# A change to a kernel

A Trainium2 kernel in Tile for eight cores. Each change is traced through the code before it is run; then its result is given, and at the end why.

## The inputs

From the reference program:

~~~python
kernel_name = 'mk_seq_preln_d1_jaxref_r8_046dd5'
~~~

The reference program's inputs, by name, type and shape, before any split over the cores:

~~~text
L0_attn_hidden_states: bfloat16 [8, 512, 256]
L0_attn_q_w: bfloat16 [2048, 256]
L0_attn_q_b: bfloat16 [2048]
L0_attn_k_w: bfloat16 [2048, 256]
L0_attn_k_b: bfloat16 [2048]
L0_attn_v_w: bfloat16 [2048, 256]
L0_attn_v_b: bfloat16 [2048]
L0_attn_a_w: bfloat16 [16, 256]
L0_attn_a_b: bfloat16 [16]
L0_attn_b_w: bfloat16 [16, 256]
L0_attn_b_b: bfloat16 [16]
L0_attn_og_w: bfloat16 [2048, 256]
L0_attn_o_w: bfloat16 [256, 2048]
L0_attn_o_b: bfloat16 [256]
L0_ffn_w_fc: bfloat16 [640, 256]
L0_ffn_w_proj: bfloat16 [256, 640]
~~~

## The kernel

This version passes the check below.

~~~python
import concourse.bass as bass
import concourse.tile as tile
from concourse import mybir
from concourse.masks import make_identity
F32 = mybir.dt.float32
BF16 = mybir.dt.bfloat16
AF = mybir.ActivationFunctionType
ALU = mybir.AluOpType
NH, D, H, L = 16, 128, 256, 512
NT = L // 128
HF = 640
NF = HF // 128
BLOCKS = [(0, 2), (2, 2)]
LN_EPS = 1e-5
NORM_EPS2 = float(D) * 1e-24
def input_shard_spec():
    return {"L0_attn_hidden_states": (("core_a", "core_b", "hbm"), None, None)}
def kernel(tc, ins, outs):
    nc = tc.nc
    x_d = ins["L0_attn_hidden_states"][0]
    out_d = outs[0]
    import contextlib
    with contextlib.ExitStack() as es:
        cst = es.enter_context(tc.sbuf_pool(name="cst", bufs=1))
        wk = es.enter_context(tc.sbuf_pool(name="wk", bufs=4))
        ps = es.enter_context(tc.psum_pool(name="ps", bufs=6))
        psy = es.enter_context(tc.psum_pool(name="psy", bufs=2))
        dr = es.enter_context(tc.tile_pool(name="dr", bufs=1, space=bass.MemoryType.DRAM))
        def mm(shape, dtype=F32, name="mm"):
            return ps.tile(shape, dtype, tag="mm", name=name)
        xt = cst.tile([128, NT, H], BF16, name="xt")
        nc.sync.dma_start(out=xt[:], in_=x_d.rearrange("(t p) f -> p t f", p=128))
        qkb_row = cst.tile([32, D], BF16, name="qkb_row")
        nc.scalar.dma_start(out=qkb_row[0:16, :], in_=ins["L0_attn_q_b"][:].rearrange("(h d) -> h d", d=D))
        nc.scalar.dma_start(out=qkb_row[16:32, :], in_=ins["L0_attn_k_b"][:].rearrange("(h d) -> h d", d=D))
        vb = cst.tile([128, NH * D], BF16, name="vb")
        nc.scalar.dma_start(out=vb[:], in_=ins["L0_attn_v_b"][:].partition_broadcast(128))
        ob = cst.tile([128, H], BF16, name="ob")
        nc.scalar.dma_start(out=ob[:], in_=ins["L0_attn_o_b"][:].partition_broadcast(128))
        bb = cst.tile([128, NH], BF16, name="bb")
        nc.scalar.dma_start(out=bb[:], in_=ins["L0_attn_b_b"][:].partition_broadcast(128))
        wT = {}
        for nm in ("q", "k", "v", "og"):
            wT[nm] = cst.tile([128, 2, NH * D], BF16, name=f"w{nm}T")
        bwT = cst.tile([128, 2, NH], BF16, name="bwT")
        owT = cst.tile([128, NH, H], BF16, name="owT")
        fcT = cst.tile([128, 2, HF], BF16, name="fcT")
        pjT = cst.tile([128, NF, H], BF16, name="pjT")
        def wload(nm, g):
            sl = slice(g * 512, (g + 1) * 512)
            nc.sync.dma_start_transpose(out=wT[nm][:, :, sl], in_=ins[f"L0_attn_{nm}_w"][sl, :])
        for g in range(4):
            wload("q", g)
            wload("k", g)
        nc.sync.dma_start_transpose(out=bwT[:], in_=ins["L0_attn_b_w"][:, :])
        for g in range(4):
            wload("v", g)
            wload("og", g)
            if g == 0:
                nc.sync.dma_start_transpose(out=owT[:], in_=ins["L0_attn_o_w"][:, :])
        nc.sync.dma_start_transpose(out=fcT[:], in_=ins["L0_ffn_w_fc"][:, :])
        nc.sync.dma_start_transpose(out=pjT[:], in_=ins["L0_ffn_w_proj"][:, :])
        ident = cst.tile([128, 128], BF16, name="ident")
        make_identity(nc, ident[:])
        ones_c = cst.tile([128, 1], BF16, name="ones_c")
        nc.vector.memset(ones_c[:], 1.0)
        ones_f = cst.tile([128, 128], F32, name="ones_f")
        nc.vector.memset(ones_f[:], 1.0)
        eps_t = cst.tile([128, 1], F32, name="eps_t")
        nc.vector.memset(eps_t[:], LN_EPS)
        mask = cst.tile([128, 128], BF16, name="mask")
        nc.gpsimd.memset(mask[:], 1.0)
        nc.gpsimd.affine_select(out=mask[:], in_=mask[:], compare_op=ALU.is_ge, fill=0.0, base=0,
                                pattern=[[1, 128]], channel_multiplier=-1)
        nc.gpsimd.memset(mask[0:64, 64:128], 0.0)
        wz = cst.tile([128, 512], BF16, name="wz")
        nc.vector.memset(wz[:], 0.0)
        wps = mm([128, 512], name="warm")
        for _ in range(11):
            nc.tensor.matmul(wps[:], lhsT=wz[:, 0:128], rhs=wz[:], start=True, stop=True)
        def rsqrt_newton(v, n):
            I32 = mybir.dt.int32
            w = wk.tile([128, n], F32, name="nw")
            nc.vector.tensor_scalar(w[:], v, LN_EPS, None, ALU.add)
            y = wk.tile([128, n], F32, name="ny")
            ti = wk.tile([128, n], I32, name="nt")
            nc.vector.tensor_scalar(ti[:], w[:].bitcast(I32), 1, None, ALU.arith_shift_right)
            nc.vector.tensor_scalar(y[:].bitcast(I32), ti[:], -1.0, 1597463007.0, ALU.mult, ALU.add)
            a = wk.tile([128, n], F32, name="na")
            for _ in range(3):
                nc.vector.tensor_tensor(a[:], y[:], y[:], ALU.mult)
                nc.vector.scalar_tensor_tensor(a[:], a[:], -0.5, w[:], ALU.mult, ALU.mult)
                nc.vector.scalar_tensor_tensor(y[:], a[:], 1.5, y[:], ALU.add, ALU.mult)
            return y
        def layernorm_T(src, tiles, dstT, nm, newton=False):
            n = len(tiles)
            mv = wk.tile([128, n, 2], F32, name=f"mv{nm}")
            rs = wk.tile([128, n], F32, name=f"rs{nm}")
            nb = wk.tile([128, n], F32, name=f"nb{nm}")
            for i, t in enumerate(tiles):
                st = wk.tile([128, 6], F32, name=f"st{nm}")
                nc.vector.bn_stats(out=st[:], in_=src(t))
                nc.vector.bn_aggr(out=mv[:, i, :], in_=st[:])
                if not newton:
                    nc.scalar.activation(rs[:, i:i + 1], mv[:, i, 1:2], AF.Sqrt, bias=eps_t[:])
                    nc.vector.reciprocal(rs[:, i:i + 1], rs[:, i:i + 1])
            if newton:
                rs = rsqrt_newton(mv[:, :, 1], n)
            for i, t in enumerate(tiles):
                hs = wk.tile([128, H], BF16, name=f"hs{nm}")
                if i % 2 == 0:
                    nc.vector.tensor_scalar(hs[:], src(t), mv[:, i, 0:1], rs[:, i:i + 1], ALU.subtract, ALU.mult)
                else:
                    nc.vector.scalar_tensor_tensor(nb[:, i:i + 1], mv[:, i, 0:1], -1.0, rs[:, i:i + 1],
                                                   ALU.mult, ALU.mult)
                    nc.scalar.activation(hs[:], src(t), AF.Identity, scale=rs[:, i:i + 1], bias=nb[:, i:i + 1])
                tp = mm([128, 2, 128], BF16, name=f"tp{nm}")
                for kb in range(2):
                    nc.tensor.transpose(tp[:, kb, :], hs[:, kb * 128:(kb + 1) * 128], ident[:])
                dst = dstT[:, :, t * 128:(t + 1) * 128]
                if i % 2 == 0:
                    nc.scalar.copy(dst, tp[:])
                else:
                    nc.vector.tensor_copy(dst, tp[:])
        hsT = cst.tile([128, 2, L], BF16, name="hsT")
        layernorm_T(lambda t: xt[:, t, :], list(range(NT)), hsT, "1")
        bps = mm([128, 32], BF16, name="bps")
        nc.tensor.transpose(bps[:], qkb_row[:], ident[0:32, 0:32])
        qkb = cst.tile([128, 32], F32, name="qkb")
        nc.vector.tensor_copy(qkb[:], bps[:])
        qT = cst.tile([128, NH, L], BF16, name="qT")
        kT = cst.tile([128, NH, L], BF16, name="kT")
        ssq = psy.tile([128, 4, 2, 4, NT], F32, name="ssq", tag="y")
        rn = cst.tile([128, 4, 2, 4, NT], F32, name="rn")
        rqd = dr.tile([64, 128], BF16, name="rqd")
        rqbc = cst.tile([128, NH * L], BF16, name="rqbc")
        def qk_head(h):
            for j, (nm, dst) in enumerate((("q", qT), ("k", kT))):
                p = mm([128, L], name="qk")
                for kb in range(2):
                    nc.tensor.matmul(p[:], lhsT=wT[nm][:, kb, h * D:(h + 1) * D], rhs=hsT[:, kb, :],
                                     start=kb == 0, stop=kb == 1)
                bias = qkb[:, j * 16 + h:j * 16 + h + 1]
                if j == 1 and h % 3 == 2:
                    nc.vector.tensor_scalar(dst[:, h, :], p[:], bias, None, ALU.add)
                else:
                    nc.scalar.activation(dst[:, h, :], p[:], AF.Identity, bias=bias)
                sq = wk.tile([128, L], BF16, name=f"sq{j}")
                eng = nc.gpsimd if j == 0 else nc.vector
                eng.tensor_tensor(sq[:], dst[:, h, :], dst[:, h, :], ALU.mult)
                for t in range(NT):
                    nc.tensor.matmul(ssq[:, h // 4, j, h % 4, t:t + 1], lhsT=sq[:, t * 128:(t + 1) * 128],
                                     rhs=ones_c[:], start=True, stop=True)
        def norms(g):
            r = rn[:, g, :, :, :].rearrange("p a h t -> p (a h t)")
            nc.vector.tensor_scalar(r, ssq[:, g, :, :, :].rearrange("p a h t -> p (a h t)"), NORM_EPS2, None, ALU.max)
            nc.scalar.activation(r, r, AF.Sqrt)
            nc.vector.reciprocal(r, r)
            rqb = wk.tile([128, 16], BF16, name="rqb")
            nc.vector.tensor_copy(rqb[:], rn[:, g, 0, :, :].rearrange("p h t -> p (h t)"))
            rqp = mm([16, 128], BF16, name="rqp")
            nc.tensor.transpose(rqp[:], rqb[:], ident[:])
            rqs = wk.tile([16, 128], BF16, name="rqs")
            nc.vector.tensor_copy(rqs[:], rqp[:])
            nc.sync.dma_start(out=rqd[g * 16:(g + 1) * 16, :], in_=rqs[:])
            sl = slice(g * 4 * L, (g + 1) * 4 * L)
            src = rqd[g * 16:(g + 1) * 16, :].rearrange("a b -> (a b)")
            nc.sync.dma_start(out=rqbc[:, sl], in_=src.partition_broadcast(128))
        for g in range(4):
            for h in range(g * 4, g * 4 + 4):
                qk_head(h)
            norms(g)
        bp = mm([128, NT, NH], name="bp")
        for t in range(NT):
            for kb in range(2):
                nc.tensor.matmul(bp[:, t, :], lhsT=hsT[:, kb, t * 128:(t + 1) * 128], rhs=bwT[:, kb, :],
                                 start=kb == 0, stop=kb == 1)
        bz = cst.tile([128, NT, NH], F32, name="bz")
        nc.vector.tensor_tensor(bz[:], bp[:], bb[:].unsqueeze(1).to_broadcast([128, NT, NH]), ALU.add)
        beta = cst.tile([128, NH, NT], F32, name="beta")
        nc.scalar.activation(beta[:].rearrange("p h t -> p t h"), bz[:], AF.Softplus)
        rkb = cst.tile([128, NH, NT], F32, name="rkb")
        for g in range(4):
            nc.vector.tensor_tensor(rkb[:, g * 4:(g + 1) * 4, :], rn[:, g, 1, :, :], beta[:, g * 4:(g + 1) * 4, :],
                                    ALU.mult)
        def ternarize(w, nm):
            wf = w[:].rearrange("p a b -> p (a b)")
            n = wf.shape[1]
            a = cst.tile([128, 1], F32, name=f"ab{nm}")
            nc.vector.tensor_reduce(a[:], wf, mybir.AxisListType.X, ALU.add, apply_absolute_value=True)
            p = mm([128, 1], name=f"abp{nm}")
            nc.tensor.matmul(p[:], lhsT=ones_f[:], rhs=a[:], start=True, stop=True)
            m = cst.tile([128, 1], F32, name=f"mean{nm}")
            nc.vector.tensor_scalar(m[:], p[:], 1.0 / (n * 128), 1e-5, ALU.mult, ALU.max)
            th = cst.tile([128, 2], F32, name=f"th{nm}")
            nc.vector.tensor_scalar(th[:, 0:1], m[:], 0.7, None, ALU.mult)
            nc.vector.tensor_scalar(th[:, 1:2], m[:], -0.7, None, ALU.mult)
            lo = cst.tile([128, n], BF16, name=f"lo{nm}")
            nc.vector.tensor_scalar(lo[:], wf, th[:, 1:2], None, ALU.is_lt)
            nc.vector.scalar_tensor_tensor(wf, wf, th[:, 0:1], lo[:], ALU.is_gt, ALU.subtract)
            return m
        m1 = ternarize(fcT, "fc")
        m2 = ternarize(pjT, "pj")
        fsc = cst.tile([128, 1], F32, name="fsc")
        nc.vector.tensor_tensor(fsc[:], m1[:], m1[:], ALU.mult)
        nc.vector.tensor_tensor(fsc[:], fsc[:], m2[:], ALU.mult)
        xo = cst.tile([128, NT, H], F32, name="xo")
        nc.gpsimd.tensor_tensor(xo[:], xt[:], ob[:].unsqueeze(1).to_broadcast([128, NT, H]), ALU.add)
        fin = cst.tile([128, NT, H], BF16, name="fin")
        hs2T = cst.tile([128, 2, L], BF16, name="hs2T")
        x1 = cst.tile([128, NT, H], F32, name="x1")
        def block(t0, nt):
            N = nt * 128
            ts = slice(t0 * 128, t0 * 128 + N)
            y = psy.tile([128, nt, H], F32, name="y", tag="y")
            vs = {}
            for g in range(4):
                for t in range(t0, t0 + nt):
                    p = mm([128, 512], name="v")
                    for kb in range(2):
                        nc.tensor.matmul(p[:], lhsT=hsT[:, kb, t * 128:(t + 1) * 128],
                                         rhs=wT["v"][:, kb, g * 512:(g + 1) * 512], start=kb == 0, stop=kb == 1)
                    v = wk.tile([128, 512], BF16, name="v_sb", bufs=6)
                    nc.vector.tensor_tensor(v[:], p[:], vb[:, g * 512:(g + 1) * 512], ALU.add)
                    vs[g, t] = v
                for h in range(g * 4, g * 4 + 4):
                    gp = mm([128, N], name="g")
                    for kb in range(2):
                        nc.tensor.matmul(gp[:], lhsT=wT["og"][:, kb, h * D:(h + 1) * D], rhs=hsT[:, kb, ts],
                                         start=kb == 0, stop=kb == 1)
                    gs = wk.tile([128, N], BF16, name="gs")
                    nc.scalar.activation(gs[:], gp[:], AF.Silu)
                    gr = wk.tile([128, N], BF16, name="gr")
                    nc.gpsimd.tensor_tensor(gr[:], gs[:], rqbc[:, h * L + t0 * 128:h * L + t0 * 128 + N], ALU.mult)
                    sp = mm([128, nt, 128], name="s")
                    sc = wk.tile([128, nt, 128], BF16, name="sc")
                    pt = wk.tile([128, nt, 128], BF16, name="pt")
                    for i in range(nt):
                        t = t0 + i
                        tsl = slice(t * 128, (t + 1) * 128)
                        nc.tensor.matmul(sp[:, i, :], lhsT=kT[:, h, tsl], rhs=qT[:, h, tsl], start=True, stop=True)
                    for i in range(nt):
                        t = t0 + i
                        nc.scalar.activation(sc[:, i, :], sp[:, i, :], AF.Copy, scale=rkb[:, h, t:t + 1])
                    nc.vector.tensor_tensor(pt[:], sc[:], mask[:].unsqueeze(1).to_broadcast([128, nt, 128]), ALU.mult)
                    op = mm([128, N], name="o")
                    for i in range(nt):
                        nc.tensor.matmul(op[:, i * 128:(i + 1) * 128], lhsT=vs[g, t0 + i][:, (h % 4) * D:(h % 4 + 1) * D],
                                         rhs=pt[:, i, :], start=True, stop=True)
                    go = wk.tile([128, N], BF16, name="go")
                    nc.vector.tensor_tensor(go[:], op[:], gr[:], ALU.mult)
                    for i in range(nt):
                        nc.tensor.matmul(y[:, i, :], lhsT=go[:, i * 128:(i + 1) * 128], rhs=owT[:, h, :],
                                         start=h == 0 and i == 0, stop=h == NH - 1, skip_group_check=True)
            nc.vector.tensor_tensor(x1[:, t0:t0 + nt, :], y[:], xo[:, t0:t0 + nt, :], ALU.add)
            tiles = list(range(t0, t0 + nt))
            layernorm_T(lambda t: x1[:, t, :], tiles, hs2T, "2", newton=t0 + nt < NT)
            f = wk.tile([128, NF, N], BF16, name="f", bufs=2)
            for c in range(NF):
                fp = mm([128, N], name="fc")
                for kb in range(2):
                    nc.tensor.matmul(fp[:], lhsT=fcT[:, kb, c * 128:(c + 1) * 128], rhs=hs2T[:, kb, ts],
                                     start=kb == 0, stop=kb == 1)
                r = wk.tile([128, N], BF16, name="r")
                nc.scalar.activation(r[:], fp[:], AF.Relu)
                nc.vector.tensor_tensor(f[:, c, :], r[:], r[:], ALU.mult)
            for i, t in enumerate(tiles):
                pp = mm([128, H], name="pj")
                for c in range(NF):
                    nc.tensor.matmul(pp[:], lhsT=f[:, c, i * 128:(i + 1) * 128], rhs=pjT[:, c, :],
                                     start=c == 0, stop=c == NF - 1)
                nc.vector.scalar_tensor_tensor(fin[:, t, :], pp[:], fsc[:], x1[:, t, :], ALU.mult, ALU.add)
        for t0, nt in BLOCKS:
            block(t0, nt)
        every = cst.tile([128, 8, NT * H], BF16, name="every")
        with tc.collective(replica_groups=[list(range(8))], shared_outs=[every[:]], sems=1) as cc:
            (recv,) = cc.sems
            cc.remote_dma_broadcast_einops(every[:], fin[:].rearrange("p t f -> p (t f)"), remote_sem=recv,
                                           repeat="R p f -> S p R f")
            cc.wait_inc(recv, 16, acquire=[every[:]])
        for r in range(8):
            eng = nc.sync if r % 2 == 0 else nc.scalar
            eng.dma_start(out=out_d[r].rearrange("(t p) f -> p t f", p=128),
                          in_=every[:, r, :].rearrange("p (t f) -> p t f", t=NT))
~~~

## The check

Each version is built for the chip and then run in the instruction-level simulator with its race detector on. The run must end, and the outputs must be finite and agree with the reference within bounds. A version can fail by a data race, a semaphore race, a deadlock, NaN or inf, wrong values, a read of memory that it has not written, or a refusal by the build. The simulator fills memory that was never written with NaN and refuses most reads of bytes that still belong to an earlier tile. Tile gives a tile its slot at its first write; tiles of one tag take their slots in the order in which the code first writes them, while other ready work may be reordered; a deadlock over slots is found when the kernel is built.

## Change 1, to the kernel above

~~~diff
--- before.py
+++ after.py
@@ -28,6 +28,8 @@
         dr = es.enter_context(tc.tile_pool(name="dr", bufs=1, space=bass.MemoryType.DRAM))
         def mm(shape, dtype=F32, name="mm"):
             return ps.tile(shape, dtype, tag="mm", name=name)
+        ET = mybir.EngineType
+        es.enter_context(tc.manual_schedule(engines={ET.PE, ET.Activation, ET.DVE, ET.Pool}))
         xt = cst.tile([128, NT, H], BF16, name="xt")
         nc.sync.dma_start(out=xt[:], in_=x_d.rearrange("(t p) f -> p t f", p=128))
         qkb_row = cst.tile([32, D], BF16, name="qkb_row")
@@ -53,13 +55,13 @@
             wload("q", g)
             wload("k", g)
         nc.sync.dma_start_transpose(out=bwT[:], in_=ins["L0_attn_b_w"][:, :])
+        nc.sync.dma_start_transpose(out=fcT[:], in_=ins["L0_ffn_w_fc"][:, :])
+        nc.sync.dma_start_transpose(out=pjT[:], in_=ins["L0_ffn_w_proj"][:, :])
         for g in range(4):
             wload("v", g)
             wload("og", g)
             if g == 0:
                 nc.sync.dma_start_transpose(out=owT[:], in_=ins["L0_attn_o_w"][:, :])
-        nc.sync.dma_start_transpose(out=fcT[:], in_=ins["L0_ffn_w_fc"][:, :])
-        nc.sync.dma_start_transpose(out=pjT[:], in_=ins["L0_ffn_w_proj"][:, :])
         ident = cst.tile([128, 128], BF16, name="ident")
         make_identity(nc, ident[:])
         ones_c = cst.tile([128, 1], BF16, name="ones_c")
@@ -134,7 +136,8 @@
         rn = cst.tile([128, 4, 2, 4, NT], F32, name="rn")
         rqd = dr.tile([64, 128], BF16, name="rqd")
         rqbc = cst.tile([128, NH * L], BF16, name="rqbc")
-        def qk_head(h):
+        sqs = {}
+        def qk_proj(h):
             for j, (nm, dst) in enumerate((("q", qT), ("k", kT))):
                 p = mm([128, L], name="qk")
                 for kb in range(2):
@@ -148,14 +151,19 @@
                 sq = wk.tile([128, L], BF16, name=f"sq{j}")
                 eng = nc.gpsimd if j == 0 else nc.vector
                 eng.tensor_tensor(sq[:], dst[:, h, :], dst[:, h, :], ALU.mult)
+                sqs[h, j] = sq
+        def qk_sums(h):
+            for j in range(2):
+                sq = sqs.pop((h, j))
                 for t in range(NT):
                     nc.tensor.matmul(ssq[:, h // 4, j, h % 4, t:t + 1], lhsT=sq[:, t * 128:(t + 1) * 128],
                                      rhs=ones_c[:], start=True, stop=True)
-        def norms(g):
+        def norms_a(g):
             r = rn[:, g, :, :, :].rearrange("p a h t -> p (a h t)")
             nc.vector.tensor_scalar(r, ssq[:, g, :, :, :].rearrange("p a h t -> p (a h t)"), NORM_EPS2, None, ALU.max)
             nc.scalar.activation(r, r, AF.Sqrt)
             nc.vector.reciprocal(r, r)
+        def norms_b(g):
             rqb = wk.tile([128, 16], BF16, name="rqb")
             nc.vector.tensor_copy(rqb[:], rn[:, g, 0, :, :].rearrange("p h t -> p (h t)"))
             rqp = mm([16, 128], BF16, name="rqp")
@@ -166,30 +174,25 @@
             sl = slice(g * 4 * L, (g + 1) * 4 * L)
             src = rqd[g * 16:(g + 1) * 16, :].rearrange("a b -> (a b)")
             nc.sync.dma_start(out=rqbc[:, sl], in_=src.partition_broadcast(128))
-        for g in range(4):
-            for h in range(g * 4, g * 4 + 4):
-                qk_head(h)
-            norms(g)
-        bp = mm([128, NT, NH], name="bp")
-        for t in range(NT):
-            for kb in range(2):
-                nc.tensor.matmul(bp[:, t, :], lhsT=hsT[:, kb, t * 128:(t + 1) * 128], rhs=bwT[:, kb, :],
-                                 start=kb == 0, stop=kb == 1)
         bz = cst.tile([128, NT, NH], F32, name="bz")
-        nc.vector.tensor_tensor(bz[:], bp[:], bb[:].unsqueeze(1).to_broadcast([128, NT, NH]), ALU.add)
-        beta = cst.tile([128, NH, NT], F32, name="beta")
-        nc.scalar.activation(beta[:].rearrange("p h t -> p t h"), bz[:], AF.Softplus)
-        rkb = cst.tile([128, NH, NT], F32, name="rkb")
-        for g in range(4):
-            nc.vector.tensor_tensor(rkb[:, g * 4:(g + 1) * 4, :], rn[:, g, 1, :, :], beta[:, g * 4:(g + 1) * 4, :],
-                                    ALU.mult)
-        def ternarize(w, nm):
+        def beta_logits():
+            bp = mm([128, NT, NH], name="bp")
+            for t in range(NT):
+                for kb in range(2):
+                    nc.tensor.matmul(bp[:, t, :], lhsT=hsT[:, kb, t * 128:(t + 1) * 128], rhs=bwT[:, kb, :],
+                                     start=kb == 0, stop=kb == 1)
+            nc.vector.tensor_tensor(bz[:], bp[:], bb[:].unsqueeze(1).to_broadcast([128, NT, NH]), ALU.add)
+        tern = {}
+        def tern_a(w, nm):
+            wf = w[:].rearrange("p a b -> p (a b)")
+            a = cst.tile([128, 1], F32, name=f"ab{nm}")
+            nc.vector.tensor_reduce(a[:], wf, mybir.AxisListType.X, ALU.add, apply_absolute_value=True)
+            tern[nm] = a
+        def tern_b(w, nm):
             wf = w[:].rearrange("p a b -> p (a b)")
             n = wf.shape[1]
-            a = cst.tile([128, 1], F32, name=f"ab{nm}")
-            nc.vector.tensor_reduce(a[:], wf, mybir.AxisListType.X, ALU.add, apply_absolute_value=True)
             p = mm([128, 1], name=f"abp{nm}")
-            nc.tensor.matmul(p[:], lhsT=ones_f[:], rhs=a[:], start=True, stop=True)
+            nc.tensor.matmul(p[:], lhsT=ones_f[:], rhs=tern[nm][:], start=True, stop=True)
             m = cst.tile([128, 1], F32, name=f"mean{nm}")
             nc.vector.tensor_scalar(m[:], p[:], 1.0 / (n * 128), 1e-5, ALU.mult, ALU.max)
             th = cst.tile([128, 2], F32, name=f"th{nm}")
@@ -198,87 +201,181 @@
             lo = cst.tile([128, n], BF16, name=f"lo{nm}")
             nc.vector.tensor_scalar(lo[:], wf, th[:, 1:2], None, ALU.is_lt)
             nc.vector.scalar_tensor_tensor(wf, wf, th[:, 0:1], lo[:], ALU.is_gt, ALU.subtract)
-            return m
-        m1 = ternarize(fcT, "fc")
-        m2 = ternarize(pjT, "pj")
+            tern[nm] = m
+        for h in range(NH + 2):
+            if h < NH:
+                qk_proj(h)
+            if h >= 2:
+                qk_sums(h - 2)
+                if (h - 2) % 4 == 3:
+                    norms_a((h - 2) // 4)
+            if h >= 6 and (h - 3) % 4 == 3:
+                norms_b((h - 3) // 4)
+            if h == 8:
+                tern_a(fcT, "fc")
+                beta_logits()
+            if h == 9:
+                tern_b(fcT, "fc")
+            if h == 10:
+                tern_a(pjT, "pj")
+            if h == 11:
+                tern_b(pjT, "pj")
         fsc = cst.tile([128, 1], F32, name="fsc")
-        nc.vector.tensor_tensor(fsc[:], m1[:], m1[:], ALU.mult)
-        nc.vector.tensor_tensor(fsc[:], fsc[:], m2[:], ALU.mult)
         xo = cst.tile([128, NT, H], F32, name="xo")
-        nc.gpsimd.tensor_tensor(xo[:], xt[:], ob[:].unsqueeze(1).to_broadcast([128, NT, H]), ALU.add)
         fin = cst.tile([128, NT, H], BF16, name="fin")
         hs2T = cst.tile([128, 2, L], BF16, name="hs2T")
         x1 = cst.tile([128, NT, H], F32, name="x1")
-        def block(t0, nt):
+        beta = cst.tile([128, NH, NT], F32, name="beta")
+        rkb = cst.tile([128, NH, NT], F32, name="rkb")
+        def betas():
+            nc.scalar.activation(beta[:].rearrange("p h t -> p t h"), bz[:], AF.Softplus)
+        def rkbs():
+            for g in range(4):
+                nc.vector.tensor_tensor(rkb[:, g * 4:(g + 1) * 4, :], rn[:, g, 1, :, :],
+                                        beta[:, g * 4:(g + 1) * 4, :], ALU.mult)
+        items = [(b, h) for b in range(len(BLOCKS)) for h in range(NH)]
+        vs, st2, ys = {}, {}, {}
+        vlist = [(b, g, t) for b, (t0, nt) in enumerate(BLOCKS) for g in range(4) for t in range(t0, t0 + nt)]
+        def v_piece(b, g, t):
+            p = mm([128, 512], name="v")
+            for kb in range(2):
+                nc.tensor.matmul(p[:], lhsT=hsT[:, kb, t * 128:(t + 1) * 128],
+                                 rhs=wT["v"][:, kb, g * 512:(g + 1) * 512], start=kb == 0, stop=kb == 1)
+            v = wk.tile([128, 512], BF16, name="v_sb", bufs=8)
+            nc.vector.tensor_tensor(v[:], p[:], vb[:, g * 512:(g + 1) * 512], ALU.add)
+            vs[g, t] = v
+        def stage_gs_pe(k):
+            b, h = items[k]
+            t0, nt = BLOCKS[b]
             N = nt * 128
-            ts = slice(t0 * 128, t0 * 128 + N)
-            y = psy.tile([128, nt, H], F32, name="y", tag="y")
-            vs = {}
-            for g in range(4):
-                for t in range(t0, t0 + nt):
-                    p = mm([128, 512], name="v")
-                    for kb in range(2):
-                        nc.tensor.matmul(p[:], lhsT=hsT[:, kb, t * 128:(t + 1) * 128],
-                                         rhs=wT["v"][:, kb, g * 512:(g + 1) * 512], start=kb == 0, stop=kb == 1)
-                    v = wk.tile([128, 512], BF16, name="v_sb", bufs=6)
-                    nc.vector.tensor_tensor(v[:], p[:], vb[:, g * 512:(g + 1) * 512], ALU.add)
-                    vs[g, t] = v
-                for h in range(g * 4, g * 4 + 4):
-                    gp = mm([128, N], name="g")
-                    for kb in range(2):
-                        nc.tensor.matmul(gp[:], lhsT=wT["og"][:, kb, h * D:(h + 1) * D], rhs=hsT[:, kb, ts],
-                                         start=kb == 0, stop=kb == 1)
-                    gs = wk.tile([128, N], BF16, name="gs")
-                    nc.scalar.activation(gs[:], gp[:], AF.Silu)
-                    gr = wk.tile([128, N], BF16, name="gr")
-                    nc.gpsimd.tensor_tensor(gr[:], gs[:], rqbc[:, h * L + t0 * 128:h * L + t0 * 128 + N], ALU.mult)
-                    sp = mm([128, nt, 128], name="s")
-                    sc = wk.tile([128, nt, 128], BF16, name="sc")
-                    pt = wk.tile([128, nt, 128], BF16, name="pt")
-                    for i in range(nt):
-                        t = t0 + i
-                        tsl = slice(t * 128, (t + 1) * 128)
-                        nc.tensor.matmul(sp[:, i, :], lhsT=kT[:, h, tsl], rhs=qT[:, h, tsl], start=True, stop=True)
-                    for i in range(nt):
-                        t = t0 + i
-                        nc.scalar.activation(sc[:, i, :], sp[:, i, :], AF.Copy, scale=rkb[:, h, t:t + 1])
-                    nc.vector.tensor_tensor(pt[:], sc[:], mask[:].unsqueeze(1).to_broadcast([128, nt, 128]), ALU.mult)
-                    op = mm([128, N], name="o")
-                    for i in range(nt):
-                        nc.tensor.matmul(op[:, i * 128:(i + 1) * 128], lhsT=vs[g, t0 + i][:, (h % 4) * D:(h % 4 + 1) * D],
-                                         rhs=pt[:, i, :], start=True, stop=True)
-                    go = wk.tile([128, N], BF16, name="go")
-                    nc.vector.tensor_tensor(go[:], op[:], gr[:], ALU.mult)
-                    for i in range(nt):
-                        nc.tensor.matmul(y[:, i, :], lhsT=go[:, i * 128:(i + 1) * 128], rhs=owT[:, h, :],
-                                         start=h == 0 and i == 0, stop=h == NH - 1, skip_group_check=True)
-            nc.vector.tensor_tensor(x1[:, t0:t0 + nt, :], y[:], xo[:, t0:t0 + nt, :], ALU.add)
-            tiles = list(range(t0, t0 + nt))
-            layernorm_T(lambda t: x1[:, t, :], tiles, hs2T, "2", newton=t0 + nt < NT)
-            f = wk.tile([128, NF, N], BF16, name="f", bufs=2)
+            gsp = mm([128, 2, N], name="gs")
+            for kb in range(2):
+                nc.tensor.matmul(gsp[:, 0, :], lhsT=wT["og"][:, kb, h * D:(h + 1) * D],
+                                 rhs=hsT[:, kb, t0 * 128:t0 * 128 + N], start=kb == 0, stop=kb == 1)
+            for i in range(nt):
+                tsl = slice((t0 + i) * 128, (t0 + i + 1) * 128)
+                nc.tensor.matmul(gsp[:, 1, i * 128:(i + 1) * 128], lhsT=kT[:, h, tsl], rhs=qT[:, h, tsl],
+                                 start=True, stop=True)
+            gs = wk.tile([128, N], BF16, name="gsb")
+            nc.scalar.activation(gs[:], gsp[:, 0, :], AF.Silu)
+            sc = wk.tile([128, nt, 128], BF16, name="sc")
+            for i in range(nt):
+                nc.scalar.activation(sc[:, i, :], gsp[:, 1, i * 128:(i + 1) * 128], AF.Copy,
+                                     scale=rkb[:, h, t0 + i:t0 + i + 1])
+            gr = wk.tile([128, N], BF16, name="gr")
+            nc.gpsimd.tensor_tensor(gr[:], gs[:], rqbc[:, h * L + t0 * 128:h * L + t0 * 128 + N], ALU.mult)
+            st2[k] = (sc, gr)
+        def stage_pt(k):
+            b, h = items[k]
+            t0, nt = BLOCKS[b]
+            sc, gr = st2[k]
+            pt = wk.tile([128, nt, 128], BF16, name="pt")
+            nc.vector.tensor_tensor(pt[:], sc[:], mask[:].unsqueeze(1).to_broadcast([128, nt, 128]), ALU.mult)
+            st2[k] = (pt, gr)
+        def stage_pv(k):
+            b, h = items[k]
+            t0, nt = BLOCKS[b]
+            N = nt * 128
+            pt, gr = st2[k]
+            op = mm([128, N], name="o")
+            for i in range(nt):
+                nc.tensor.matmul(op[:, i * 128:(i + 1) * 128],
+                                 lhsT=vs[h // 4, t0 + i][:, (h % 4) * D:(h % 4 + 1) * D],
+                                 rhs=pt[:, i, :], start=True, stop=True)
+            go = wk.tile([128, N], BF16, name="go")
+            nc.vector.tensor_tensor(go[:], op[:], gr[:], ALU.mult)
+            st2[k] = go
+        def stage_y(k):
+            b, h = items[k]
+            t0, nt = BLOCKS[b]
+            go = st2.pop(k)
+            if h == 0:
+                ys[b] = psy.tile([128, nt, H], F32, name="y", tag="y")
+            for i in range(nt):
+                nc.tensor.matmul(ys[b][:, i, :], lhsT=go[:, i * 128:(i + 1) * 128], rhs=owT[:, h, :],
+                                 start=h == 0 and i == 0, stop=h == NH - 1, skip_group_check=True)
+        fts = {}
+        def ffn_x1(b):
+            t0, nt = BLOCKS[b]
+            nc.vector.tensor_tensor(x1[:, t0:t0 + nt, :], ys[b][:], xo[:, t0:t0 + nt, :], ALU.add)
+        def ffn_ln(b, newton):
+            t0, nt = BLOCKS[b]
+            layernorm_T(lambda t: x1[:, t, :], list(range(t0, t0 + nt)), hs2T, "2", newton=newton)
+        def ffn_fc(b, c):
+            t0, nt = BLOCKS[b]
+            N = nt * 128
+            if c == 0:
+                fts[b] = wk.tile([128, NF, N], BF16, name="f", bufs=2)
+            fp = mm([128, N], name="fc")
+            for kb in range(2):
+                nc.tensor.matmul(fp[:], lhsT=fcT[:, kb, c * 128:(c + 1) * 128],
+                                 rhs=hs2T[:, kb, t0 * 128:t0 * 128 + N], start=kb == 0, stop=kb == 1)
+            r = wk.tile([128, N], BF16, name="r")
+            nc.scalar.activation(r[:], fp[:], AF.Relu)
+            nc.vector.tensor_tensor(fts[b][:, c, :], r[:], r[:], ALU.mult)
+        def ffn_pj(b, i):
+            t0, nt = BLOCKS[b]
+            t = t0 + i
+            pp = mm([128, H], name="pj")
             for c in range(NF):
-                fp = mm([128, N], name="fc")
-                for kb in range(2):
-                    nc.tensor.matmul(fp[:], lhsT=fcT[:, kb, c * 128:(c + 1) * 128], rhs=hs2T[:, kb, ts],
-                                     start=kb == 0, stop=kb == 1)
-                r = wk.tile([128, N], BF16, name="r")
-                nc.scalar.activation(r[:], fp[:], AF.Relu)
-                nc.vector.tensor_tensor(f[:, c, :], r[:], r[:], ALU.mult)
-            for i, t in enumerate(tiles):
-                pp = mm([128, H], name="pj")
-                for c in range(NF):
-                    nc.tensor.matmul(pp[:], lhsT=f[:, c, i * 128:(i + 1) * 128], rhs=pjT[:, c, :],
-                                     start=c == 0, stop=c == NF - 1)
-                nc.vector.scalar_tensor_tensor(fin[:, t, :], pp[:], fsc[:], x1[:, t, :], ALU.mult, ALU.add)
-        for t0, nt in BLOCKS:
-            block(t0, nt)
-        every = cst.tile([128, 8, NT * H], BF16, name="every")
-        with tc.collective(replica_groups=[list(range(8))], shared_outs=[every[:]], sems=1) as cc:
-            (recv,) = cc.sems
-            cc.remote_dma_broadcast_einops(every[:], fin[:].rearrange("p t f -> p (t f)"), remote_sem=recv,
-                                           repeat="R p f -> S p R f")
-            cc.wait_inc(recv, 16, acquire=[every[:]])
-        for r in range(8):
-            eng = nc.sync if r % 2 == 0 else nc.scalar
-            eng.dma_start(out=out_d[r].rearrange("(t p) f -> p t f", p=128),
-                          in_=every[:, r, :].rearrange("p (t f) -> p t f", t=NT))
+                nc.tensor.matmul(pp[:], lhsT=fts[b][:, c, i * 128:(i + 1) * 128], rhs=pjT[:, c, :],
+                                 start=c == 0, stop=c == NF - 1)
+            nc.vector.scalar_tensor_tensor(fin[:, t, :], pp[:], fsc[:], x1[:, t, :], ALU.mult, ALU.add)
+        every = cst.tile([128, NT, 8, H], BF16, name="every")
+        vq = list(vlist)
+        v_piece(*vq.pop(0))
+        v_piece(*vq.pop(0))
+        betas()
+        rkbs()
+        stage_gs_pe(0)
+        v_piece(*vq.pop(0))
+        stage_gs_pe(1)
+        stage_pt(0)
+        v_piece(*vq.pop(0))
+        nc.gpsimd.tensor_tensor(xo[:], xt[:], ob[:].unsqueeze(1).to_broadcast([128, NT, H]), ALU.add)
+        nc.vector.tensor_tensor(fsc[:], tern["fc"][:], tern["fc"][:], ALU.mult)
+        nc.vector.tensor_tensor(fsc[:], fsc[:], tern["pj"][:], ALU.mult)
+        nk = len(items)
+        done_v = 4
+        for k in range(nk + 1):
+            if k < nk:
+                stage_pv(k)
+            if k + 2 < nk:
+                stage_gs_pe(k + 2)
+            if 1 <= k:
+                stage_y(k - 1)
+            if k + 1 < nk:
+                stage_pt(k + 1)
+            b, h = items[min(k, nk - 1)]
+            want = (b * NH + h + 8) // 4 * BLOCKS[0][1]
+            if vq and (k % 2 == 0) and done_v < want + BLOCKS[0][1]:
+                v_piece(*vq.pop(0))
+                done_v += 1
+            j = k - NH
+            if j == 1:
+                ffn_x1(0)
+            if j == 2:
+                ffn_ln(0, True)
+            if 4 <= j < 4 + NF:
+                ffn_fc(0, j - 4)
+            if 10 <= j < 10 + BLOCKS[0][1]:
+                ffn_pj(0, j - 10)
+        b = len(BLOCKS) - 1
+        ffn_x1(b)
+        ffn_ln(b, False)
+        for c in range(NF):
+            ffn_fc(b, c)
+        for i in range(BLOCKS[b][1]):
+            ffn_pj(b, i)
+        for b, (t0, nt) in enumerate(BLOCKS):
+            with tc.collective(replica_groups=[list(range(8))], shared_outs=[every[:]], sems=1) as cc:
+                (recv,) = cc.sems
+                ev = every[:, t0:t0 + nt, :, :]
+                for i in range(nt):
+                    cc.remote_dma_broadcast_einops(every[:, t0 + i, :, :], fin[:, t0 + i, :], remote_sem=recv,
+                                                   repeat="R p f -> S p R f")
+                cc.wait_inc(recv, 16 * nt, acquire=[ev])
+            for i in range(nt):
+                t = t0 + i
+                nc.sync.dma_start(out=out_d[:, t * 128:(t + 1) * 128, :].rearrange("r p f -> p r f"),
+                                  in_=every[:, t, :, :])
~~~

### Trace

1. The diff, hunk by hunk.
   - `manual_schedule` covers PE, Activation, DVE and Pool.
   - The `fcT` and `pjT` transposes move ahead of the `v`/`og` loads on `nc.sync`.
   - `qk_head` splits into `qk_proj` and `qk_sums`, joined by `sqs` (tags `sq0`, `sq1`); `norms` splits into `norms_a` (`ssq`, `rn`) and `norms_b` (`rqb`, `rqp`, `rqs`, `rqd`, `rqbc`).
   - `bp`/`bz` move into `beta_logits`; `ternarize` splits into `tern_a`/`tern_b`. A loop `for h in range(NH + 2)` drives them all.
   - `block` becomes staged functions. `gs` and `s` share one PSUM tile `gsp`, and `v_sb` goes from 6 to 8 slots.
   - `every` becomes [128, NT, 8, H], with two collectives and one output DMA per tile.

2. Transposes. All of them stay on `nc.sync`, so there is still one transposing stream. The Trainium skill's DMA page names corruption only between streams on different queues. `fcT` and `pjT` are written whole before `tern_a` at h = 8 and h = 10 reads them. Closed.

3. Lagged sums: does a `sq` slot get reused early? `qk_sums(h - 2)` runs after `qk_proj(h)`, so three heads are live per tag against 4 slots. At h = 4, head 4 takes the slot of head 0 only for a fifth tile, and head 0 was consumed at h = 2. Trips h = 2 to 17 sum heads 0 to 15, so every `sqs` entry is popped. Closed.

4. `norms_a` trips. The condition `(h - 2) % 4 == 3` holds at h = 5, 9, 13, 17, giving groups 0, 1, 2, 3. All of `rn` is written before `rkbs()`. `ssq` is 4*2*4*4*4 = 512 bytes, in one bank. Its matmuls each have `start=True, stop=True`, and by the skill's PSUM page a start clears bits, not data, so earlier groups' sums remain.

5. `norms_b` trips. The line is `if h >= 6 and (h - 3) % 4 == 3:` with `norms_b((h - 3) // 4)`. h = 6 gives 3 % 4 = 3, group 0. h = 10 gives group 1. h = 14 gives 11 % 4 = 3, group 2. Group 3 requires h - 3 = 15, so h = 18. `range(NH + 2)` is `range(18)`, whose last value is 17, and 14 % 4 = 2 there. Is group 3 called elsewhere? After the loop come `betas()`, `rkbs()`, `v_piece`, the stages and the FFN functions; none calls `norms_b`. The only call is the one in the loop.

6. Who writes `rqbc[:, 6144:8192]`? The single writer is the broadcast DMA in `norms_b`, with `sl = slice(g * 4 * L, (g + 1) * 4 * L)`: columns 0–2047, 2048–4095, 4096–6143 for g = 0, 1, 2. Columns 6144–8191 have no writer. The reader is `rqbc[:, h * L + t0 * 128:h * L + t0 * 128 + N]` in `stage_gs_pe`. For h = 12, b = 0 this is 6144–6399, in the unwritten part; likewise heads 13, 14, 15 in both blocks. The removed loop `for g in range(4): ... norms(g)` did write it.

7. What comes back? `rqbc` is one tile of `cst` with `bufs=1`, and its first three quarters are written, so the tile owns its slot; the bytes are not another tile's. They are never written, and such SBUF holds NaN. `gr = gs * rqbc` on Pool yields NaN at item 12, then `go` in `stage_pv(12)`, then `stage_y(12)` contracts it over partitions into `ys[0]`. `x1`, the layernorm, and `fin` follow, all NaN. This holds on every schedule.

8. Could something earlier stop it: a slot deadlock on `v_sb`? Four pieces precede the loop. k = 0, 2, 4, 6 bring pieces 5 to 8. At k = 8, want = 16 // 4 * 2 = 8 and 8 < 10, so piece 9 takes the slot of piece 1, last read by `stage_pv(3)`. k = 12 takes piece 3's slot, last read at k = 7. k = 22 brings piece 16. Needs: k = 8 wants pieces 5 and 6, there after k = 2; k = 16 wants 9 and 10, there after k = 10; k = 28 wants 15 and 16. Closed.

9. PSUM slots. `mm` has six slots; at most `op(k)`, `gsp(k + 2)`, a `v` piece and an FFN tile are near each other, each read by ACT or DVE instructions standing in the same trip, before the next trip's tiles. `psy` gets `ssq`, `ys[0]`, `ys[1]` over 2 slots; `ys[1]` is first written at k = 17 and takes the slot of `ssq`, last read by `norms_a(3)`. Closed.

10. `gsp` is [128, 2, 256] F32, 2048 bytes, one bank. The gate's two matmuls finish before the score matmuls with `start=True` clear bits, and nothing accumulates on the gate afterwards. `ys[b]` starts only at h == 0, i == 0, and i = 1 overwrites on cleared bits. Closed.

11. `sc` and `gr` live for items k to k + 2, three against four slots; `pt` and `go` for fewer. `bz` is written at h = 8 before `betas()`. `tern["fc"]` holds the mean from h = 9 and `tern["pj"]` from h = 11, before `fsc`. `fcT` is ternarized before `ffn_fc(0, 0)` at k = 20. Closed.

12. Collectives. Block 0 waits 32 for two broadcasts and block 1 likewise, each on its own `recv`, where the earlier form waited 16 for one. The regions `every[:, 0:2]` and `every[:, 2:4]` are disjoint. The output DMA shapes agree: [128, 8, 256] each side. How semaphores of two collectives are allotted is not printed. The operands remain legal: Pool touches only SBUF in `gr` and `xo`.

13. Weighing. The missing `norms_b(3)` is certain and sits before any collective result. The slots close, so the build should finish. The read of unwritten `rqbc` columns gives NaN rather than a refusal, since no earlier tile owns the bytes; a report of the unwritten read itself is the near alternative. The forecast is a failure by NaN on the way to the output.

Verdict before the run: it produces NaN or inf (chance of passing: 3 in 100).

### Result

The version read memory that it had not written, or went out of bounds.

~~~text
concourse.bass_interp.WorkerFailure: Worker process crashed during simulation: 1 (exit code 1), 2 (exit code 1), 3 (exit code 1), 4 (exit code 1), 5 (exit code 1), 6 (exit code 1), 7 (exit code 1), 8 (exit code 1)
Worker 1 raised RuntimeError: Attempt to read data for sbuf tensor rqbc_237 (id: 41) accessed memory that's uninitialized
(The other workers' errors are in this exception's `raised`, and on stderr.)
~~~

## Trying a fix

Steps 5 and 6 found this fault. The message's `rqbc_237` (id 41) is `rqbc`, read in `stage_gs_pe` at columns 6144–8191, the part that only group 3 writes. The repair must supply `norms_b(3)` once, after `norms_a(3)` and before item 12.

~~~diff
--- before.py
+++ after.py
@@ -221,4 +221,5 @@
             if h == 11:
                 tern_b(pjT, "pj")
+        norms_b(NH // 4 - 1)
         fsc = cst.tile([128, 1], F32, name="fsc")
         xo = cst.tile([128, NT, H], F32, name="xo")
~~~

`norms_b(3)` follows the trip h = 17, where `norms_a(3)` has filled `rn`, so all 8192 columns of `rqbc` get a writer before `stage_gs_pe(12)`. It adds one `rqp` tile, read at once by DVE, and one `rqb` and one `rqs`, each the fourth tile of a tag with four slots, so no slot cycle arises. The remaining risk lies in what the crash hid: the two collectives, each with its 32 counts and the shared `every`. The counts match two broadcasts of 16, so passing is likely. Chance of passing: 85 in 100.

The patched version passed the check.

The run confirms that the call `norms_b(NH // 4 - 1)` supplies the missing quarter of `rqbc`, and the simulator then finds no other fault, in the collectives included; the patched version was not run on a chip. The patch cures the fault. It adds no order beyond what the change intended and gives up no part of it. Group 3's call now stands outside the pipelined loop, and no other place needs mending.

## Why change 1 failed

The deciding rule comes from the check: a version can fail by a read of memory that it has not written. Owning the slot is not enough, because each column that a `tensor_tensor` reads needs a writer. Before the change, `norms(g)` ran inside `for g in range(4)`, so every group filled its quarter, and no delay could push the last one past the end of a loop.

A chip would be harmed (not run): the code multiplies the gates of four heads by whatever those bytes hold, not by the reciprocals of the query norms.

The trace in hindsight. The missing call was found before the run, but the way it shows was not: the run stopped at the read, and no NaN was reported. Steps 5 and 6 decided it.

Step 7 is false: "yields NaN at item 12". The simulator raised an error on the read, so no product of the unwritten columns was formed. Step 13 is false: "gives NaN rather than a refusal". The refusal came, which that step had kept only as the near alternative; the choice was a guess about the checker.

The counts recomputed in steps 3, 4, 6 and 8 hold. Step 9 undercounts with "an FFN tile": at k = 18 `ffn_ln(0, True)` writes two `tp` tiles, so that trip writes five `mm` tiles, still within six slots. Step 1 misnames one tile: the PSUM tiles merged into `gsp` are the earlier `gp` and `sp`, while `gs` was the SBUF output of the Silu. Step 11 overcounts `sc`: `stage_pt` reads the tile of item k in trip k - 1, so only the tiles of items k + 1 and k + 2 are live in trip k; the four slots suffice either way. Step 12 left semaphore allotment to unprinted lines. The failing run leaves it open; the patched version shows no reported fault there.

To carry over. When a loop is software-pipelined, evaluate each delayed stage's condition for its last group against the loop's final value, and check that in any tile it fills slice by slice, each slice that is read has been written before that read.
